# A change to a kernel

A Trainium2 kernel in raw Bass. Each change is traced through the code before it is run; then its result is given, and at the end why.

## The inputs

The reference program's inputs, by name, type and shape:

~~~text
x: float32 [64, 32, 512]
cond_128: float32 [64, 128]
fside_S_0: float32 [32]
L0_cond_W0: float32 [128, 128]
L0_cond_b0: float32 [128]
L0_cond_W1: float32 [128, 128]
L0_cond_b1: float32 [128]
L0_cond_W2: float32 [128, 8]
L0_cond_b2: float32 [8]
L0_cond_weight: float32 [8, 32, 32, 1]
L0_cond_bias_k: float32 [8, 32]
L0_attn_in_proj_w: float32 [10304, 512]
L0_attn_conv_weight: float32 [6144, 4]
L0_attn_conv_bias: float32 [6144]
L0_attn_dt_bias: float32 [64]
L0_attn_A_log: float32 [64]
L0_attn_D: float32 [64]
L0_attn_norm_weight: float32 [4096]
L0_attn_out_proj_w: float32 [512, 4096]
L0_cond2_weight: float32 [32, 8, 9]
L0_cond2_c_weight: float32 [32, 128]
L0_ffn_weight: float32 [512, 512]
L0_ffn_bias: float32 [512]
L0_ffn_centroids: float32 [64, 512]
L0_ffn_assignments: int32 [512]
~~~

## The kernel

This version passes the check below. Parts that the changes do not touch are left out, as marked.

~~~python
from contextlib import ExitStack
import concourse.bass as bass
from concourse import mybir
from concourse.alu_op_type import AluOpType as ALU
F32 = mybir.dt.float32
FR = mybir.dt.float32r
I32 = mybir.dt.int32
ACT = mybir.ActivationFunctionType
AX = mybir.AxisListType
NT = 16
NS = 32
XP = 520
RW = 3
RO = 2
C_ID, C_U, C_GM, C_WM, C_ONE, C_R, C_V, C_B4, C_T16, C_IOTA, C_END = 0, 128, 256, 384, 512, 640, 768, 800, 804, 820, 821
P_CW, P_CB, P_D, P_NW, P_B0, P_B1, P_DTB, P_AL, P_FS, P_END = 0, 192, 240, 272, 304, 305, 306, 307, 308, 309
GELU_IN = 128 + 128 + 64 + 8
class Queue:
    def __init__(self, book, step=1):
        self.items, self.book = [], book
    def wait(self, kind, key):
        self.items.append(("wait", kind, key))
    def op(self, fn, kind=None, key=None, step=1):
        if kind is not None:
            events = self.book.setdefault(kind, {})
            assert key not in events, (kind, key)
            events[key] = (len(events) + 1) * step
        self.items.append(("op", fn, kind, step))
    def emit(self, eng, sems):
        seen = {}
        for it in self.items:
            if it[0] == "wait":
                v = self.book[it[1]][it[2]]
                if seen.get(it[1], 0) < v:
                    eng.wait_ge(sems[it[1]], v)
                    seen[it[1]] = v
            else:
                ins = it[1](eng)
                if it[2] is not None:
                    ins.then_inc(sems[it[2]], it[3])
def adaln_attn_ffn_kernel(nc, x, emb, gin, b2, wbank, biask, w_in, w_dt, w_out, prm, cst, cw4, ctxw,
                          w_ffn, b_ffn, asg, x2s, out):
    ctx = ExitStack()
    with ctx:
        def sb(name, shape, dt=F32):
            return ctx.enter_context(nc.sbuf_tensor(name, shape, dt))
        acc = sb("acc", [128, NT, XP])
        xh = sb("xh", [128, 4, 1024], FR)
        xl = sb("xl", [128, 4, 1024], FR)
# ... lines 50 to 54 left out
        yl = sb("yl", [128, 2, 512], FR)
# ... lines 56 to 59 left out
        al = sb("al", [128, 8, 64], FR)
# ... lines 61 to 83 left out
        rs = sb("rs", [128, 4])
        mh = sb("mh", [128, 2])
        C = sb("C", [128, C_END])
        P = sb("P", [128, P_END])
        AW = sb("AW", [128, NT, 32])
        agb = sb("agb", [64, 32])
        bd = sb("bd", [128, 128])
        ab = sb("ab", [64, 128])
        sm = sb("sm", [64, 64])
        scol = sb("scol", [128, 2])
        gin_t = y[:, 0, 0:GELU_IN]
        w4 = sb("w4", [128, 3, 32])
        cxb = sb("cxb", [128, NT])
        s4 = sb("s4", [128, 8])
        pmx = sb("pmx", [128, 64])
        ex = sb("ex", [128, 2, 64])
        PS = ctx.enter_context(nc.psum_tensor("PS", [128, 8, 512], F32))
        PP, PT, PG, PY, PO = (0, 1), 2, 3, (4, 5), (6, 7)
# ... lines 102 to 104 left out
        f = lambda a: a.bitcast(F32)
        def bc(a, *shape):
            return a.to_broadcast(list(shape))
        sp.op(lambda e: e.dma_start(gin_t, gin), "ld_g", 0, 16)
# ... lines 109 to 121 left out
        def load_w(u, m):
            q = 10 * u + m
            if q >= RW:
                qq = q - RW
                sp.wait("w_lo", (qq // 10, qq % 10))
                sp.wait("w_hi", (qq // 10, qq % 10))
            sp.op(lambda e: e.dma_start(rw[:, q % RW, :], w_in[(10 * (u % 8) + m)]), f"ld_w{q % RW}", (u, m), 16)
        def load_o(u, j):
            q = 4 * u + j
            if q >= RO:
                qq = q - RO
                sp.wait("o_lo", (qq // 4, qq % 4))
                sp.wait("o_hi", (qq // 4, qq % 4))
            sp.op(lambda e: e.dma_start(ro[:, q % RO, :], w_out[4 * (u % 8) + j]), f"ld_o{q % RO}", (u, j), 16)
        def split_w_hi(u, m):
            q = 10 * u + m
            act.wait(f"ld_w{q % RW}", (u, m))
            if u >= 1:
                act.wait("proj", (2 * u - 1, m))
            act.op(lambda e: e.copy(wh[:, m, :], rw[:, q % RW, :]), "w_hi", (u, m))
        def split_w_lo(u, m):
            q = 10 * u + m
            pool.wait("w_hi", (u, m))
            pool.op(lambda e: e.tensor_tensor(wl[:, m, :], rw[:, q % RW, :], f(wh[:, m, :]), ALU.subtract), "w_lo", (u, m))
        def split_o_hi(u, j):
            q, c = 4 * u + j, P_NW + 4 * (u % 8) + j
            act.wait(f"ld_o{q % RO}", (u, j))
            if u >= 1:
                act.wait("O", (2 * u - 1, 3))
            act.op(lambda e: e.mul(oh[:, j, :], ro[:, q % RO, :], P[:, c:c + 1]), "o_hi", (u, j))
        def split_o_lo(u, j):
            q, c = 4 * u + j, P_NW + 4 * (u % 8) + j
            dve.wait("o_hi", (u, j))
            dve.op(lambda e: e.scalar_tensor_tensor(out=ol[:, j, :], in0=ro[:, q % RO, :], scalar=P[:, c:c + 1],
                                                    in1=f(oh[:, j, :]), op0=ALU.mult, op1=ALU.subtract), "o_lo", (u, j))
# ... lines 157 to 181 left out
        dve.op(lambda e: e.tensor_tensor(lg, PS[0:64, PT, 0:8], b2t, ALU.add), "sx", 0)
        dve.wait("sx", 0)
        dve.op(lambda e: e.tensor_reduce(nm1, lg, AX.X, ALU.max, negate=True), "sx", 1)
        act.wait("sx", 1)
        act.op(lambda e: e.activation(eb, lg, ACT.Exp, bias=nm1, accum_out=sm1), "sxe", 0)
        dve.wait("sxe", 0)
        dve.op(lambda e: e.reciprocal(rc1, sm1), "sx", 2)
        dve.wait("sx", 2)
        dve.op(lambda e: e.tensor_scalar(att, eb, rc1, None, ALU.mult), "sx", 3)
        dve.wait("sx", 3)
        attx = cb[0:64, 1, 0:128].rearrange("p (t k) -> p t k", t=16)
        dve.op(lambda e: e.tensor_tensor(attx, bc(att.rearrange("p (o k) -> p o k", o=1), 64, 16, 8),
                                         bc(C[0:64, C_T16:C_T16 + 16].rearrange("p (t o) -> p t o", o=1), 64, 16, 8),
                                         ALU.mult), "sx", 4)
        pe.wait("sx", 4)
        pe.wait("ld_bk", 0)
        pe.op(lambda e: e.matmul(PS[:, PY[0], 0:128], C[0:64, C_R:C_R + 128], cb[0:64, 1, 0:128], start=True, stop=True), "mix", 0)
        pe.op(lambda e: e.transpose(PS[0:8, PY[1], 0:64], att, C[0:64, C_ID:C_ID + 64]), "mix", 1)
        attr = big[:, 4096:4224].rearrange("p (t k) -> p t k", t=16)
        attT = pb[0:8, 1, 64:128]
        dve.wait("mix", 0)
        dve.op(lambda e: e.tensor_copy(big[:, 4096:4224], PS[:, PY[0], 0:128]), "mx", 0)
        dve.wait("mix", 1)
        dve.op(lambda e: e.tensor_copy(attT, PS[0:8, PY[1], 0:64]), "mx", 1)
        pe.wait("mx", 1)
        pe.op(lambda e: e.matmul(PS[0:64, PG, 64:96], attT, bkt, start=True, stop=True), "mix", 2)
        dve.wait("mix", 2)
        dve.op(lambda e: e.tensor_copy(agb[:, :], PS[0:64, PG, 64:96]), "mx", 2)
        dve.wait("ld_wb", 0)
        dve.wait("mx", 0)
        for c in range(4):
            tmp = big[:, 1024 * c:1024 * c + 1024].rearrange("p (t o k) -> p t o k", t=4, o=32)
            dve.op(lambda e, c=c, tmp=tmp: e.tensor_tensor(
                tmp, bc(attr[:, 4 * c:4 * c + 4, :].rearrange("p t (o k) -> p t o k", o=1), 128, 4, 32, 8),
                bc(wb.rearrange("p (u o) k -> p u o k", u=1), 128, 4, 32, 8), ALU.mult), "mxa", c)
            dve.wait("mxa", c)
            dve.op(lambda e, c=c, tmp=tmp: e.tensor_reduce(AW[:, 4 * c:4 * c + 4, :], tmp, AX.X, ALU.add), "aw", c)
        dve.wait("ld_c4", 0)
        dve.op(lambda e: e.tensor_tensor(w4[:, :, :].rearrange("p q o -> p (q o)"), y[:, 1, 0:96], C[:, C_WM:C_WM + 96],
                                         ALU.mult), "w4", 0)
        pe.wait("ld_cx", 0)
        pe.wait("mx", 0)
        pe.op(lambda e: e.matmul(PS[:, PY[0], 128:192], yq[:, 0:128], eT, start=True, stop=True), "cx", 0)
        cxt = yq[:, 128:192].rearrange("p (t b) -> p t b", b=4)
        dve.wait("cx", 0)
        dve.op(lambda e: e.tensor_tensor(cxt, PS[:, PY[0], 128:192].rearrange("p (t b) -> p t b", b=4),
                                         bc(C[:, C_B4:C_B4 + 4].rearrange("p (o b) -> p o b", o=1), 128, 16, 4), ALU.mult),
               "cxm", 0)
        dve.wait("cxm", 0)
        dve.op(lambda e: e.tensor_reduce(yq[:, 192:208], cxt, AX.X, ALU.add), "cxm", 1)
        dve.wait("cxm", 1)
        dve.op(lambda e: e.tensor_scalar(cxb[:, :], yq[:, 192:208], P[:, P_FS:P_FS + 1], None, ALU.add), "cxm", 2)
        dve.wait("ld_p", 0)
        dve.op(lambda e: e.tensor_scalar(s4[64:128, 0:1], P[64:128, P_AL:P_AL + 1], 80.0, None, ALU.min), "al", 0)
        act.wait("al", 0)
        act.op(lambda e: e.activation(s4[64:128, 1:2], s4[64:128, 0:1], ACT.Exp), "rate", 0)
        dve.wait("rate", 0)
        dve.wait("sc", 3)
        dve.op(lambda e: e.tensor_scalar(scol[64:128, 0:1], s4[64:128, 1:2], -1.0, None, ALU.mult), "al", 1)
        act.wait("ld_wd", 0)
        act.op(lambda e: e.copy(wdh[:, :], cb[:, 0, :]), "wd", 0)
        dve.wait("wd", 0)
        dve.op(lambda e: e.tensor_tensor(wdl[:, :], cb[:, 0, :], f(wdh[:, :]), ALU.subtract), "wdl", 0)
        def X_dve(T):
            if T >= 1:
                dve.wait("X", T - 1)
            dve.wait("aw", T // 4)
            dve.op(lambda e: e.tensor_tensor(
                bd[:, :].rearrange("p (b o) -> p b o", b=4), bc(AW[:, T:T + 1, :], 128, 4, 32),
                bc(C[:, C_B4:C_B4 + 4].rearrange("p (b o) -> p b o", o=1), 128, 4, 32), ALU.mult), "bd", T)
            dve.wait("mx", 2)
            dve.op(lambda e: e.tensor_tensor(
                ab[:, :].rearrange("p (b o) -> p b o", b=4), bc(agb[:, :].rearrange("p (u o) -> p u o", u=1), 64, 4, 32),
                bc(C[0:64, C_ID + 4 * T:C_ID + 4 * T + 4].rearrange("p (b o) -> p b o", o=1), 64, 4, 32), ALU.mult), "ab", T)
        def X_pe(T, free):
            pe.wait("bd", T)
            pe.wait("ab", T)
            pe.wait(f"ld_x{T // 4}", 0)
            for w in free:
                pe.wait(*w)
            for k in range(4):
                pe.op(lambda e, k=k: e.matmul(PS[:, PT, 128 * k:128 * k + 128], acc[:, T, 4 + 128 * k:132 + 128 * k],
                                              bd[:, :], start=True, stop=False))
                fn = lambda e, k=k: e.matmul(PS[:, PT, 128 * k:128 * k + 128], C[0:64, C_ONE:C_ONE + 128], ab[:, :],
                                             start=False, stop=True)
                pe.op(fn, "X", T) if k == 3 else pe.op(fn)
        def X_split(T, dst_h=None):
            a = 128 * (T % 8)
            src = PS[:, PT, :].rearrange("p (k t) -> p k t", k=4)
            act.wait("X", T)
            act.op(lambda e: e.copy(xh[:, :, a:a + 128], src), "xh", T)
            dve.wait("xh", T)
            dve.op(lambda e: e.tensor_tensor(xl[:, :, a:a + 128], src, f(xh[:, :, a:a + 128]), ALU.subtract), "xl", T)
        def D_pe(b):
            a = 512 * (b % 2)
            pe.wait("wd", 0)
            pe.wait("wdl", 0)
            pe.wait("xl", 4 * b + 3)
            n = 0
            for k in range(4):
                for w, v in ((wdh, xh), (wdh, xl), (wdl, xh)):
                    fn = lambda e, k=k, w=w, v=v, n=n: e.matmul(PS[:, PT, :], w[:, 128 * k:128 * k + 128], v[:, k, a:a + 512],
                                                                start=(n == 0), stop=(n == 11))
                    pe.op(fn, "D", b) if n == 11 else pe.op(fn)
                    n += 1
        v0, v1, v2, v3 = y[:, 0, :], y[:, 1, :], yq[:, :], yg[:, :]
        def D_chain(b, n=None):
            st = [0]
            def step(fn):
                dve.op(fn, "dch", (b, st[0]))
                dve.wait("dch", (b, st[0]))
                st[0] += 1
            act.wait("D", b)
            if b == 0:
                act.wait("cx", 0)
                act.wait("cxm", 2)
                act.wait("w4", 0)
            if b >= 1:
                act.wait("DT", b - 1)
            if n is not None and n >= 1:
                act.wait("yl", (n - 1, 3))
                act.wait("ys1", (n - 1, 3))
            act.op(lambda e: e.activation(v0, PS[:, PT, :], ACT.Identity, bias=P[:, P_DTB:P_DTB + 1]), "dv", b)
            dve.wait("dv", b)
            step(lambda e: e.scalar_tensor_tensor(out=v1, in0=v0, scalar=-1.0, in1=v0, op0=ALU.mult, op1=ALU.min))
            act.wait("dch", (b, 0))
            act.op(lambda e: e.activation(v2, v1, ACT.Exp), "de", b)
            dve.wait("de", b)
            step(lambda e: e.tensor_scalar(v1, v2, 2.0, None, ALU.add))
            step(lambda e: e.reciprocal(v3, v1))
            step(lambda e: e.tensor_tensor(v1, v2, v3, ALU.mult))
            step(lambda e: e.tensor_tensor(v2, v1, v1, ALU.mult))
            step(lambda e: e.tensor_scalar(v3, v2, 1.0 / 17.0, None, ALU.mult))
            for c in (15, 13, 11, 9, 7, 5, 3):
                step(lambda e, c=c: e.scalar_tensor_tensor(out=v3, in0=v3, scalar=1.0 / c, in1=v2, op0=ALU.add, op1=ALU.mult))
            step(lambda e: e.scalar_tensor_tensor(out=v3, in0=v3, scalar=1.0, in1=v1, op0=ALU.add, op1=ALU.mult))
            step(lambda e: e.tensor_scalar(v1, v0, 0.0, None, ALU.max))
            step(lambda e: e.scalar_tensor_tensor(out=v3, in0=v3, scalar=2.0, in1=v1, op0=ALU.mult, op1=ALU.add))
            dve.wait("al", 1)
            dve.op(lambda e: e.tensor_scalar(v1, v3, scol[:, 0:1], scol[:, 1:2], ALU.mult, ALU.max), "dsp", b)
        def DT_pe(b, free):
            pe.wait("dsp", b)
            pe.wait("dv", b)
            for w in free:
                pe.wait(*w)
            for i in range(4):
                fn = lambda e, i=i: e.transpose(PS[:, PO[0], 128 * i:128 * i + 128], v1[:, 128 * i:128 * i + 128], ident)
                pe.op(fn, "DT", b) if i == 3 else pe.op(fn)
        def DT_split(b):
            a = 4 * (b % 2)
            src = PS[:, PO[0], :].rearrange("p (i c) -> p i c", i=4)
            act.wait("DT", b)
            act.op(lambda e: e.copy(dtt[:, a:a + 4, :], src[:, :, 0:64]), "dtt", b)
            act.op(lambda e: e.copy(ah[:, a:a + 4, :], src[:, :, 64:128]), "ah", b)
            dve.wait("ah", b)
            dve.op(lambda e: e.tensor_tensor(al[:, a:a + 4, :], src[:, :, 64:128], f(ah[:, a:a + 4, :]), ALU.subtract), "alo", b)
        shared = [("mx", 2)]
        def who(n):
            return n // 16, (n % 16) // 2, n % 2
        def proj(n, m):
# ... lines 342 to 344 left out
            pe.wait("w_lo", (u, m))
            pe.wait("xl", 4 * (2 * half + tb) + 3)
            if q >= 2:
                pe.wait("ev", divmod(q - 2, 10))
# ... lines 349 to 356 left out
        def evac(n, m):
# ... lines 358 to 361 left out
            if m < 6:
                z = 6 * n + m
                if z >= 2:
                    act.wait("tap", (*divmod(z - 2, 6), 2))
                    act.wait("silu", divmod(z - 2, 6))
                c = 6 * g + m
                if z == 0:
                    act.wait("mx", 1)
                    act.wait("aw", 3)
                    act.wait("mix", 2)
                if z == 1 or z == 0:
                    act.wait("wdl", 0)
                act.op(lambda e: e.copy(pb[:, z % 2, :], PS[:, bank, :]), "pc", (n, m))
                act.op(lambda e: e.activation(cb[:, z % 2, :], PS[:, bank, :], ACT.Identity, bias=P[:, P_CB + c:P_CB + c + 1],
                                              scale=P[:, P_CW + 4 * c + 3:P_CW + 4 * c + 4]), "ev", (n, m))
            else:
                if n >= 1:
                    act.wait("yg", (n - 1, 3))
                act.op(lambda e: e.activation(gate[:, m - 6, :], PS[:, bank, :], ACT.Silu), "ev", (n, m))
        def taps(n, m):
            half, g, tb = who(n)
# ... lines 383 to 406 left out
        def xsd_op(n, j):
            half, g, tb = who(n)
            act.wait("silu", (n, 2 + j))
            if n >= 1:
                act.wait("y", (n - 1, 3))
            c = P_D + 4 * g + j
            act.op(lambda e: e.mul(xsd[:, j, :], xs[:, j, :], P[:, c:c + 1]), "xsd", (n, j))
        def av(n):
            half, g, tb = who(n)
            b = 2 * half + tb
            pool.wait("dtt", b)
            pool.wait("ah", b)
            pool.wait("alo", b)
            if n >= 1:
                pool.wait("O", (n - 1, 3))
            for src, dst, kind in ((ah, avh, "avh"), (al, avl, "avl")):
                pool.op(lambda e, src=src, dst=dst: e.tensor_tensor(
                    dst.rearrange("p (i h t) -> p i h t", i=4, h=8),
                    bc(f(src[:, 4 * tb:4 * tb + 4, 8 * g:8 * g + 8]).rearrange("p i (h o) -> p i h o", o=1), 128, 4, 8, 32),
                    bc(C[:, C_V:C_V + 32].rearrange("p (a b t) -> p a b t", a=1, b=1), 128, 4, 8, 32), ALU.mult), kind, n)
        def seg(n):
            pe.wait("avh", n)
            pe.wait("avl", n)
            pe.wait("uf", 0)
            if n == 0:
                pe.wait("alo", 0)
            for r in range(2):
                if n >= 1:
                    pe.wait("acc", (n - 1, 2 + r))
                pe.op(lambda e, r=r: e.matmul(PS[:, PO[r], :], uf[:, :], avh[:, 512 * r:512 * r + 512], start=True, stop=False))
                pe.op(lambda e, r=r: e.matmul(PS[:, PO[r], :], uf[:, :], avl[:, 512 * r:512 * r + 512], start=False, stop=True),
                      "seg", (n, r))
        def expo(n):
            for r in range(2):
                act.wait("seg", (n, r))
                if n >= 1:
                    act.wait("M", (n - 1, 3))
                act.op(lambda e, r=r: e.activation(Lt[:, 512 * r:512 * r + 512], PS[:, PO[r], :], ACT.Exp), "L", (n, r))
        def A(n, i):
            z, a = 4 * n + i, 128 * i
            if i == 0 and n in block_at:
                pe.wait("dv", block_at[n])
            for m in range(6):
                pe.wait("silu", (n, m))
# ... lines 451 to 459 left out
            pe.op(lambda e: e.matmul(PS[:, PG, 128 * (i % 2):128 * (i % 2) + 128], Bs[:, a:a + 128], Cs[:, a:a + 128],
                                     start=True, stop=True), "G", (n, i))
        def A_dve(n, i):
            half, g, tb = who(n)
            z, r = 4 * n + i, i % 2
            dve.wait("T", (n, i))
            dve.wait("dtt", 2 * half + tb)
            if z >= 2:
                dve.wait("Y", divmod(z - 2, 4))
            dve.op(lambda e: e.tensor_tensor(
                dtx[:, r, :].rearrange("p (h c) -> p h c", h=8), PS[:, PT, :].rearrange("p (h c) -> p h c", h=8),
                bc(dtt[:, 4 * tb + i, 8 * g:8 * g + 8].rearrange("p (h o) -> p h o", o=1), 128, 8, 64), ALU.mult), "dtx", (n, i))
            dve.wait("G", (n, i))
            if z >= 2:
                dve.wait("M", divmod(z - 2, 4))
            dve.op(lambda e: e.tensor_tensor(gmt[:, r, :], PS[:, PG, 128 * r:128 * r + 128], C[:, C_GM:C_GM + 128], ALU.mult),
                   "Gm", (n, i))
        def M_dve(n, i):
            r = i % 2
            if i >= 2 or n >= 1:
                dve.wait("Y", divmod(4 * n + i - 2, 4))
            dve.wait("L", (n, i // 2))
            dve.wait("Gm", (n, i))
            dve.op(lambda e: e.tensor_tensor(
                Mb[:, r], bc(Lt[:, 256 * i:256 * i + 256].rearrange("p (h o t) -> p h o t", h=8, o=1), 128, 8, 4, 32),
                bc(gmt[:, r, :].rearrange("p (o q t) -> p o q t", o=1, q=4), 128, 8, 4, 32), ALU.mult), "M", (n, i))
        def Y(n, i):
            z, r = 4 * n + i, i % 2
            pe.wait("M", (n, i))
            pe.wait("dtx", (n, i))
            if z >= 2:
                pe.wait("y", divmod(z - 2, 4))
            for h in range(8):
                c = 64 * (h % 2)
                fn = lambda e, h=h, c=c: e.matmul(PS[c:c + 64, PY[r], 128 * (h // 2):128 * (h // 2) + 128],
                                                  dtx[:, r, 64 * h:64 * h + 64], Mb[:, r, h], start=True, stop=True)
                pe.op(fn, "Y", (n, i)) if h == 7 else pe.op(fn)
        def y_dve(n, i):
            z, r, a = 4 * n + i, i % 2, 128 * i
            dve.wait("Y", (n, i))
            for j in range(4):
                dve.wait("xsd", (n, j))
            if n in block_at and i == 0:
                dve.wait("DT", block_at[n])
            if z == 0:
                dve.wait("DT", 0)
            if z >= 2:
                dve.wait("yq", divmod(z - 2, 4))
                dve.wait("yg", divmod(z - 2, 4))
            dve.op(lambda e: e.tensor_tensor(y[:, r, :].rearrange("p (j t) -> p j t", j=4),
                                             PS[:, PY[r], :].rearrange("p (j t) -> p j t", j=4),
                                             xsd[:, :, a:a + 128], ALU.add), "y", (n, i))
            dve.wait("y", (n, i))
            for m in range(6, 10):
                dve.wait("ev", (n, m))
            if z >= 1:
                dve.wait("yl", divmod(z - 1, 4))
            dve.op(lambda e: e.tensor_tensor(yg[:, :].rearrange("p (j t) -> p j t", j=4),
                                             y[:, r, :].rearrange("p (j t) -> p j t", j=4),
                                             gate[:, :, a:a + 128], ALU.mult), "yg", (n, i))
        def y_act(n, i):
            z, r = 4 * n + i, i % 2
            act.wait("y", (n, i))
            if n in block_at and i == 0:
                act.wait("dsp", block_at[n])
            if z >= 1:
                act.wait("ys1", divmod(z - 1, 4))
            act.op(lambda e: e.activation(yq[:, :], y[:, r, :], ACT.Square), "yq", (n, i))
            act.wait("yg", (n, i))
            act.wait("seg", (n, 1))
            if z >= 2:
                act.wait("O", divmod(z - 2, 4))
            act.op(lambda e: e.copy(yh[:, r, :], yg[:, :]), "yh", (n, i))
        def y_pool(n, i):
            z, r = 4 * n + i, i % 2
            pool.wait("yq", (n, i))
            if z >= 1:
                pool.wait("ys2", divmod(z - 1, 4))
            pool.op(lambda e: e.tensor_tensor(ysum[:, :], yq[:, 0:256], yq[:, 256:512], ALU.add), "ys1", (n, i))
            pool.wait("ys1", (n, i))
            if z >= 2:
                pool.wait("S", divmod(z - 2, 4))
            pool.op(lambda e: e.tensor_tensor(yss[:, r, :], ysum[:, 0:128], ysum[:, 128:256], ALU.add), "ys2", (n, i))
            pool.wait("yh", (n, i))
            pool.op(lambda e: e.tensor_tensor(yl[:, r, :], yg[:, :], f(yh[:, r, :]), ALU.subtract), "yl", (n, i))
        def S(n, i):
            z, r = 4 * n + i, i % 2
            pe.wait("ys2", (n, i))
            pe.wait(*shared[0])
            shared[0] = ("var", (n, i))
            pe.op(lambda e: e.matmul(PS[:, PG, 256 + 128 * r:384 + 128 * r], yss[:, r, :], C[:, C_ONE:C_ONE + 128],
                                     start=True, stop=True), "S", (n, i))
        def rstd_dve(n, i):
            z, r = 4 * n + i, i % 2
            dve.wait("S", (n, i))
            if z >= 4:
                dve.wait("rs", divmod(z - 4, 4))
            dve.op(lambda e: e.tensor_scalar(vr[:, i:i + 1], PS[:, PG, 256 + 128 * r:257 + 128 * r], 1.0 / 512.0, 1e-5,
                                             ALU.mult, ALU.add), "var", (n, i))
        def rstd_pool(n, i):
            z = 4 * n + i
            pool.wait("var", (n, i))
            pool.wait("sc", 3)
            if z >= 4:
                pool.wait("acc", divmod(z - 4, 4))
            pool.op(lambda e: e.tensor_tensor(rs[:, i:i + 1], vr[:, i:i + 1], mh[:, 0:1], ALU.pow), "rs", (n, i))
        def O(n, i):
            z, r, u = 4 * n + i, i % 2, n // 2
            pe.wait("yh", (n, i))
            pe.wait("yl", (n, i))
            pe.wait("o_lo", (u, 3))
            if i < 2:
# ... lines 572 to 575 left out
            if z >= 2:
                pe.wait("acc", divmod(z - 2, 4))
            q = 0
            for j in range(4):
                for v, w in ((yh, oh), (yh, ol), (yl, oh)):
# ... lines 581 to 583 left out
                    q += 1
        def add_out(n, i):
            half, g, tb = who(n)
            T, r = 8 * half + 4 * tb + i, i % 2
            dve.wait("O", (n, i))
            dve.wait("rs", (n, i))
            dve.wait("X", T)
            if n >= 2 and g >= 1:
                dve.wait("acc", (n - 2, i))
            dve.op(lambda e: e.scalar_tensor_tensor(out=acc[:, T, 4:516], in0=PS[:, PO[r], :], scalar=rs[:, i:i + 1],
                                                    in1=acc[:, T, 4:516], op0=ALU.mult, op1=ALU.add), "acc", (n, i))
        for T in range(4):
            X_dve(T)
            X_pe(T, [("mix", 2), ("xl", T - 1)] if T else [("sx", 0)])
            X_split(T)
        D_pe(0)
        D_chain(0)
        for m in range(10):
            split_w_hi(0, m)
            split_w_lo(0, m)
        block_at = {0: 1, 15: 2, 16: 3}
        def X_tile(T, n):
            free = [("xl", T - 1), ("dv", (T - 1) // 4)] if T % 4 == 0 else [("xl", T - 1)]
            if n >= 1:
                free.append(("dtx", (n - 1, 3)))
            X_pe(T, free)
            X_split(T)
        def stage(n):
            real, prev = n < NS, n >= 1
            b = block_at.get(n)
            for m in range(10 if real else 6):
                if prev:
                    if m <= 1:
                        A_dve(n - 1, m + 2)
                        M_dve(n - 1, m + 2)
                    if m <= 3:
                        y_dve(n - 1, m)
                        y_act(n - 1, m)
                        y_pool(n - 1, m)
                    if 2 <= m <= 5:
                        rstd_dve(n - 1, m - 2)
                        rstd_pool(n - 1, m - 2)
                        add_out(n - 1, m - 2)
                if real:
                    if m == (6 if n == 0 else 5):
                        av(n)
                    if m == 8:
                        A_dve(n, 0)
                    if m == 9:
                        A_dve(n, 1)
                        M_dve(n, 0)
                        M_dve(n, 1)
                if b is not None and 2 <= m <= 5:
                    X_dve(4 * b + m - 2)
                if real:
# ... lines 639 to 653 left out
                    if n % 2 == 1 and n < NS - 1:
                        split_w_hi(n // 2 + 1, m)
                        split_w_lo(n // 2 + 1, m)
                if n == 0 and m == 1:
                    DT_pe(0, [])
                    DT_split(0)
                if b is not None:
                    if 2 <= m <= 5:
                        X_tile(4 * b + m - 2, n)
                    if m == 5:
                        D_pe(b)
                        D_chain(b, n)
                if prev:
                    if m <= 2:
                        Y(n - 1, m + 1)
                    if 1 <= m <= 4:
                        O(n - 1, m - 1)
                        S(n - 1, m - 1)
                if real:
                    if m == 7:
                        seg(n)
# ... lines 675 to 692 left out
        def last_acc(T):
            return ("acc", (16 * (T // 8) + 14 + (T // 4) % 2, T % 4))
        def store_x2(T):
            sp.wait(*last_acc(T))
            sp.wait("pad", 1)
            sp.op(lambda e: e.dma_start(x2s[T], acc[:, T, :]), f"sx{T // 4}", T, 16)
        def G_of(T):
            w = (wh, wl)[(T % 4) // 2][:, :, :].rearrange("p a b -> p (a b)").bitcast(F32)
            return w[:, 2068 * (T % 2):2068 * (T % 2) + 2068].rearrange("p (b c) -> p b c", b=4)
        def load_G(T):
            sp.wait(f"sx{T // 4}", 4 * (T // 4) + 3)
            if T < 4:
                sp.wait("proj", (end_n, 4 if T % 2 == 0 else 8))
            else:
                sp.wait("cv", T - 4)
            for j in range(4):
                src = bass.AP(x2s.tensor, T * 128 * XP + j, [[XP, 32], [32 * XP, 4], [1, 517]])
                sp.op(lambda e, j=j, src=src: e.dma_start(G_of(T)[32 * j:32 * j + 32], src), f"ld_G{T % 4}", (T, j), 16)
# ... lines 711 to 719 left out
        def x3_slot(f32r, T):
            return f32r[:, 2304 + 512 * (T % 3):2816 + 512 * (T % 3)]
# ... lines 722 to 750 left out
        for T in range(8, 12):
            store_x2(T)
        def weights2(k):
            act.wait(f"ld_f{k}", 0)
            act.wait("proj", (end_n, 9))
            act.op(lambda e: e.copy(fh[:, k, :], raws[k]), "fh", k)
            pool.wait("fh", k)
            pool.op(lambda e: e.tensor_tensor(fl[:, k, :], raws[k], f(fh[:, k, :]), ALU.subtract), "fl", k)
        def one_hot():
            dve.wait("ld_as", 0)
            dve.op(lambda e: e.tensor_copy(asf, asi), "oh0", 0)
            dve.wait("oh0", 0)
            dve.wait("M", (end_n, 3))
            dve.op(lambda e: e.tensor_scalar(ohf, asf, C[0:64, C_IOTA:C_IOTA + 1], None, ALU.is_equal), "oh1", 0)
            dve.op(lambda e: e.memset(pmx[:, :], 0.0), "pm", -1)
        spots = [big[:, 2048 + 512 * T:2560 + 512 * T] for T in range(14)] + [dtx[:, 0, :], dtx[:, 1, :]]
        qs = sb("qs", [128, NT])
        def conv2(T):
# ... lines 769 to 774 left out
            G = G_of(T)
# ... lines 776 to 780 left out
        def x3_act(T):
            act.wait("cv", T)
            if T >= 2:
                act.wait("xt", T - 2)
            else:
                act.wait("T", (end_n, 3))
            act.op(lambda e: e.activation(xs[:, T % 2, :], PS[:, PP[T % 2], :], ACT.Identity, bias=cxb[:, T:T + 1]), "x3", T)
        def turn(T):
            pe.wait("x3", T)
            if T >= 1:
                pe.wait("x3l", T - 1)
            else:
                pe.wait("dtx", (end_n, 3))
            for k in range(4):
                fn = lambda e, k=k: e.transpose(PS[:, PT, 128 * k:128 * k + 128], xs[:, T % 2, 128 * k:128 * k + 128], ident)
                pe.op(fn, "xt", T) if k == 3 else pe.op(fn)
        def x3_split(T):
            act.wait("xt", T)
            if T >= 3:
                act.wait("ff", T - 3)
            act.op(lambda e: e.copy(x3_slot(xhf, T), PS[:, PT, :]), "x3h", T)
            dve.wait("x3h", T)
            dve.op(lambda e: e.tensor_tensor(x3_slot(xlf, T), PS[:, PT, :], f(x3_slot(xhf, T)), ALU.subtract), "x3l", T)
        def ffn(T):
            banks = (PY, PO)[T % 2]
            pe.wait("x3l", T)
            pe.wait("fl", 3)
            if T >= 2:
                pe.wait("dn", (T - 2, 1))
            else:
                pe.wait("y" if T == 0 else "acc", (end_n, 3))
            for c in range(2):
                q = 0
                for k in range(4):
                    for v, w in ((xhf, fh), (xhf, fl), (xlf, fh)):
                        fn = lambda e, k=k, v=v, w=w, q=q, c=c: e.matmul(
                            PS[:, banks[c], 0:288], x3_slot(v, T)[:, 128 * k:128 * k + 128],
                            w[:, k, 288 * c:288 * c + 288], start=(q == 0), stop=(q == 11))
                        pe.op(fn, "ff", T) if (q == 11 and c == 1) else pe.op(fn)
                        q += 1
        def ffn_ops(T):
            r = T % 2
            banks = (PY, PO)[r]
            lgt = PS[:, banks[1], 224:288]
            nm, sx, rc = s4[:, 2 + r:3 + r], s4[:, 4 + r:5 + r], s4[:, 6 + r:7 + r]
            d = spots[T]
            dve.wait("ff", T)
            if T >= 1:
                dve.wait("fn", T - 1)
                dve.wait("q", T - 1)
            dve.op(lambda e: e.tensor_reduce(s4[:, 0:1], lgt, AX.X, ALU.max), "fm", T)
            dve.wait("fm", T)
            dve.op(lambda e: e.tensor_scalar(nm, s4[:, 0:1], -10.0, None, ALU.mult), "fn", T)
            act.wait("fn", T)
            if T >= 2:
                act.wait("pm", T - 2)
                act.wait("qm", T - 2)
            act.op(lambda e: e.activation(ex[:, r, :], lgt, ACT.Exp, bias=nm, scale=10.0, accum_out=sx), "se", T)
            dve.wait("ld_bf", 0)
            if T == 0:
                dve.wait("yh", (end_n, 3))
                dve.wait("Y", (end_n, 3))
            dve.op(lambda e: e.tensor_tensor(d[:, 0:288], PS[:, banks[0], 0:288], bB[:, 0:288], ALU.add), "dn", (T, 0))
            dve.wait("se", T)
            dve.op(lambda e: e.tensor_tensor(d[:, 288:512], PS[:, banks[1], 0:224], bB[:, 288:512], ALU.add), "dn", (T, 1))
            dve.op(lambda e: e.reciprocal(rc, sx), "frc", T)
            dve.wait("frc", T)
            dve.op(lambda e: e.tensor_scalar(ex[:, r, :], ex[:, r, :], rc, None, ALU.mult), "pp", T)
            dve.wait("pp", T)
            dve.wait("pm", T - 1)
            dve.op(lambda e: e.tensor_tensor(pmx[:, :], pmx[:, :], ex[:, r, :], ALU.max), "pm", T)
            dve.op(lambda e: e.tensor_reduce(s4[:, 1:2], ex[:, r, :], AX.X, ALU.max), "qm", T)
            dve.wait("qm", T)
            dve.op(lambda e: e.tensor_scalar(qs[:, T:T + 1], s4[:, 1:2], 0.01, None, ALU.is_gt), "q", T)
            dve.wait("q", T)
            dve.op(lambda e: e.scalar_tensor_tensor(out=d, in0=d, scalar=qs[:, T:T + 1], in1=acc[:, T, 4:516],
                                                    op0=ALU.mult, op1=ALU.add), "res", T)
        def second(step):
            if step < NT:
                conv2(step)
                x3_act(step)
            if 1 <= step <= NT:
                turn(step - 1)
                x3_split(step - 1)
            if 2 <= step <= NT + 1:
                ffn(step - 2)
                ffn_ops(step - 2)
            if step == 4:
                for T in range(12, 16):
                    store_x2(T)
            if step + 4 < NT:
                load_G(step + 4)
        for n in range(NS + 1):
            stage(n)
        for step in range(4, NT + 2):
            second(step)
        pe.wait("pm", NT - 1)
        pe.wait("x3l", NT - 1)
        pe.op(lambda e: e.transpose(PS[0:64, PT, 0:128], pmx[:, :], ident), "pt", 0)
        dve.wait("pt", 0)
        csel = gmt[0:64, 0, 0:128]
        dve.op(lambda e: e.tensor_reduce(sm[:, 40:41], PS[0:64, PT, 0:128], AX.X, ALU.max), "cs", 0)
        dve.wait("cs", 0)
        dve.op(lambda e: e.tensor_scalar(csel, bc(sm[:, 40:41], 64, 128), 0.01, None, ALU.is_gt), "cs", 1)
# ... lines 885 to 889 left out
        for T in range(NT):
            dve.wait("res", T)
            dve.wait(f"sx{T // 4}", 4 * (T // 4) + 3)
            dve.op(lambda e, T=T: e.copy_predicated(acc[:, T, 4:516], PS[:, PG, :].bitcast(I32), spots[T]), "fin", T)
            sp.wait("fin", T)
            sp.op(lambda e, T=T: e.dma_start(out[T], acc[:, T, 4:516]), "st", T, 16)
        sp.wait("st", NT - 1)
        sems = {k: ctx.enter_context(nc.semaphore("s_" + k)) for k in book}
        block = ctx.enter_context(nc.Block())
# ... lines 899 to 903 left out
def kernel(x, cond_128, fside_S_0, L0_cond_W0, L0_cond_b0, L0_cond_W1, L0_cond_b1, L0_cond_W2, L0_cond_b2,
# ... lines 905 to 910 left out
    A = np.asarray
# ... lines 912 to 915 left out
    b2 = np.tile(A(L0_cond_b2)[None, :], (64, 1))
    wbank = np.tile(A(L0_cond_weight)[..., 0].transpose(2, 1, 0).reshape(32, 256), (4, 1))
    wi = A(L0_attn_in_proj_w)
    def lay(rows):
        return wi[rows].T.reshape(4, 128, 128).transpose(1, 0, 2).reshape(128, 512)
# ... lines 921 to 934 left out
    dtb = np.tile(A(L0_attn_dt_bias), 2)[:, None]
    alog = np.tile(A(L0_attn_A_log), 2)[:, None]
    prm = cat([cwp, cbp, Dp, nw, A(L0_cond_b0)[:, None], A(L0_cond_b1)[:, None], dtb, alog, np.tile(A(fside_S_0), 4)[:, None]], axis=1)
# ... lines 938 to 955 left out
    wt = np.tile(w2.transpose(1, 2, 0), (4, 1, 1))
    cw4 = np.concatenate([np.stack([wt[:, j], wt[:, 4 + j], wt[:, 8]], axis=1) for j in range(4)]).reshape(128, 96)
    ctxw = np.tile(A(L0_cond2_c_weight).T, (1, 4))
    w_ffn = cat([A(L0_ffn_weight).T, A(L0_ffn_centroids).T], axis=1).reshape(4, 128, 576)
    b_ffn = np.tile(cat([A(L0_ffn_bias), np.zeros(64, np.float32)])[None, :], (128, 1))
    asg = np.tile(A(L0_ffn_assignments)[None, :], (64, 1))
# ... lines 962 to 965 left out
    for name, a in arrays.items():
        a = np.ascontiguousarray(a)
        maps[f"in_{name}"] = a
        args.append(nc.dram_tensor(f"in_{name}", a.shape, mybir.dt.from_np(a.dtype), kind="ExternalInput").ap())
    o = nc.dram_tensor("out_x", (16, 128, 512), F32, kind="ExternalOutput").ap()
    x2s = nc.dram_tensor("x2s", (16, 128, XP), F32, kind="Internal").ap()
# ... lines 972 to 975 left out
~~~

## The check

Each version is built for the chip and then run in the instruction-level simulator with its race detector on. The run must end, and the outputs must be finite and agree with the reference within bounds. A version can fail by a data race, a semaphore race, a deadlock, NaN or inf, wrong values, a read of memory that it has not written, or a refusal by the build. The simulator fills memory that was never written with NaN and refuses most reads of bytes that still belong to an earlier tile.

## Change 1, to the kernel above

~~~diff
--- before.py
+++ after.py
@@ -14,6 +14,7 @@
 RO = 2
 C_ID, C_U, C_GM, C_WM, C_ONE, C_R, C_V, C_B4, C_T16, C_IOTA, C_END = 0, 128, 256, 384, 512, 640, 768, 800, 804, 820, 821
 P_CW, P_CB, P_D, P_NW, P_B0, P_B1, P_DTB, P_AL, P_FS, P_END = 0, 192, 240, 272, 304, 305, 306, 307, 308, 309
+ATANH = (0.3333333366025886, 0.19999853166420317, 0.14296178984803795, 0.10853288028800023, 0.11612164156967222)
 GELU_IN = 128 + 128 + 64 + 8
 class Queue:
     def __init__(self, book, step=1):
@@ -87,8 +88,8 @@
         P = sb("P", [128, P_END])
         AW = sb("AW", [128, NT, 32])
         agb = sb("agb", [64, 32])
-        bd = sb("bd", [128, 128])
-        ab = sb("ab", [64, 128])
+        bd2 = sb("bd", [128, 2, 128])
+        ab2 = sb("ab", [64, 2, 128])
         sm = sb("sm", [64, 64])
         scol = sb("scol", [128, 2])
         gin_t = y[:, 0, 0:GELU_IN]
@@ -209,13 +210,14 @@
         dve.op(lambda e: e.tensor_copy(agb[:, :], PS[0:64, PG, 64:96]), "mx", 2)
         dve.wait("ld_wb", 0)
         dve.wait("mx", 0)
-        for c in range(4):
+        def mixing_weights(c):
             tmp = big[:, 1024 * c:1024 * c + 1024].rearrange("p (t o k) -> p t o k", t=4, o=32)
             dve.op(lambda e, c=c, tmp=tmp: e.tensor_tensor(
                 tmp, bc(attr[:, 4 * c:4 * c + 4, :].rearrange("p t (o k) -> p t o k", o=1), 128, 4, 32, 8),
                 bc(wb.rearrange("p (u o) k -> p u o k", u=1), 128, 4, 32, 8), ALU.mult), "mxa", c)
             dve.wait("mxa", c)
             dve.op(lambda e, c=c, tmp=tmp: e.tensor_reduce(AW[:, 4 * c:4 * c + 4, :], tmp, AX.X, ALU.add), "aw", c)
+        mixing_weights(0)
         dve.wait("ld_c4", 0)
         dve.op(lambda e: e.tensor_tensor(w4[:, :, :].rearrange("p q o -> p (q o)"), y[:, 1, 0:96], C[:, C_WM:C_WM + 96],
                                          ALU.mult), "w4", 0)
@@ -242,32 +244,36 @@
         act.op(lambda e: e.copy(wdh[:, :], cb[:, 0, :]), "wd", 0)
         dve.wait("wd", 0)
         dve.op(lambda e: e.tensor_tensor(wdl[:, :], cb[:, 0, :], f(wdh[:, :]), ALU.subtract), "wdl", 0)
+        def X_bank(T):
+            return (PT, PO[0], PO[1], PY[1])[T] if T < 4 else PT
         def X_dve(T):
-            if T >= 1:
-                dve.wait("X", T - 1)
+            bd, ab = bd2[:, T % 2, :], ab2[:, T % 2, :]
+            if T >= 2:
+                dve.wait("X", T - 2)
             dve.wait("aw", T // 4)
             dve.op(lambda e: e.tensor_tensor(
-                bd[:, :].rearrange("p (b o) -> p b o", b=4), bc(AW[:, T:T + 1, :], 128, 4, 32),
+                bd.rearrange("p (b o) -> p b o", b=4), bc(AW[:, T:T + 1, :], 128, 4, 32),
                 bc(C[:, C_B4:C_B4 + 4].rearrange("p (b o) -> p b o", o=1), 128, 4, 32), ALU.mult), "bd", T)
             dve.wait("mx", 2)
             dve.op(lambda e: e.tensor_tensor(
-                ab[:, :].rearrange("p (b o) -> p b o", b=4), bc(agb[:, :].rearrange("p (u o) -> p u o", u=1), 64, 4, 32),
+                ab.rearrange("p (b o) -> p b o", b=4), bc(agb[:, :].rearrange("p (u o) -> p u o", u=1), 64, 4, 32),
                 bc(C[0:64, C_ID + 4 * T:C_ID + 4 * T + 4].rearrange("p (b o) -> p b o", o=1), 64, 4, 32), ALU.mult), "ab", T)
         def X_pe(T, free):
+            bd, ab, bank = bd2[:, T % 2, :], ab2[:, T % 2, :], X_bank(T)
             pe.wait("bd", T)
             pe.wait("ab", T)
             pe.wait(f"ld_x{T // 4}", 0)
             for w in free:
                 pe.wait(*w)
             for k in range(4):
-                pe.op(lambda e, k=k: e.matmul(PS[:, PT, 128 * k:128 * k + 128], acc[:, T, 4 + 128 * k:132 + 128 * k],
-                                              bd[:, :], start=True, stop=False))
-                fn = lambda e, k=k: e.matmul(PS[:, PT, 128 * k:128 * k + 128], C[0:64, C_ONE:C_ONE + 128], ab[:, :],
+                pe.op(lambda e, k=k: e.matmul(PS[:, bank, 128 * k:128 * k + 128], acc[:, T, 4 + 128 * k:132 + 128 * k],
+                                              bd, start=True, stop=False))
+                fn = lambda e, k=k: e.matmul(PS[:, bank, 128 * k:128 * k + 128], C[0:64, C_ONE:C_ONE + 128], ab,
                                              start=False, stop=True)
                 pe.op(fn, "X", T) if k == 3 else pe.op(fn)
         def X_split(T, dst_h=None):
             a = 128 * (T % 8)
-            src = PS[:, PT, :].rearrange("p (k t) -> p k t", k=4)
+            src = PS[:, X_bank(T), :].rearrange("p (k t) -> p k t", k=4)
             act.wait("X", T)
             act.op(lambda e: e.copy(xh[:, :, a:a + 128], src), "xh", T)
             dve.wait("xh", T)
@@ -286,39 +292,46 @@
                     n += 1
         v0, v1, v2, v3 = y[:, 0, :], y[:, 1, :], yq[:, :], yg[:, :]
         def D_chain(b, n=None):
-            st = [0]
+            count = [0]
             def step(fn):
-                dve.op(fn, "dch", (b, st[0]))
-                dve.wait("dch", (b, st[0]))
-                st[0] += 1
-            act.wait("D", b)
-            if b == 0:
-                act.wait("cx", 0)
-                act.wait("cxm", 2)
-                act.wait("w4", 0)
-            if b >= 1:
-                act.wait("DT", b - 1)
-            if n is not None and n >= 1:
-                act.wait("yl", (n - 1, 3))
-                act.wait("ys1", (n - 1, 3))
-            act.op(lambda e: e.activation(v0, PS[:, PT, :], ACT.Identity, bias=P[:, P_DTB:P_DTB + 1]), "dv", b)
-            dve.wait("dv", b)
-            step(lambda e: e.scalar_tensor_tensor(out=v1, in0=v0, scalar=-1.0, in1=v0, op0=ALU.mult, op1=ALU.min))
-            act.wait("dch", (b, 0))
-            act.op(lambda e: e.activation(v2, v1, ACT.Exp), "de", b)
-            dve.wait("de", b)
-            step(lambda e: e.tensor_scalar(v1, v2, 2.0, None, ALU.add))
-            step(lambda e: e.reciprocal(v3, v1))
-            step(lambda e: e.tensor_tensor(v1, v2, v3, ALU.mult))
-            step(lambda e: e.tensor_tensor(v2, v1, v1, ALU.mult))
-            step(lambda e: e.tensor_scalar(v3, v2, 1.0 / 17.0, None, ALU.mult))
-            for c in (15, 13, 11, 9, 7, 5, 3):
-                step(lambda e, c=c: e.scalar_tensor_tensor(out=v3, in0=v3, scalar=1.0 / c, in1=v2, op0=ALU.add, op1=ALU.mult))
-            step(lambda e: e.scalar_tensor_tensor(out=v3, in0=v3, scalar=1.0, in1=v1, op0=ALU.add, op1=ALU.mult))
-            step(lambda e: e.tensor_scalar(v1, v0, 0.0, None, ALU.max))
-            step(lambda e: e.scalar_tensor_tensor(out=v3, in0=v3, scalar=2.0, in1=v1, op0=ALU.mult, op1=ALU.add))
-            dve.wait("al", 1)
-            dve.op(lambda e: e.tensor_scalar(v1, v3, scol[:, 0:1], scol[:, 1:2], ALU.mult, ALU.max), "dsp", b)
+                if count[0]:
+                    dve.wait("dch", (b, count[0] - 1))
+                dve.op(fn, "dch", (b, count[0]))
+                count[0] += 1
+            def first():
+                act.wait("D", b)
+                if b == 0:
+                    act.wait("cx", 0)
+                    act.wait("cxm", 2)
+                    act.wait("w4", 0)
+                else:
+                    act.wait("DT", b - 1)
+                    if n >= 1:
+                        act.wait("yl", (n - 1, 3))
+                        act.wait("ys1", (n - 1, 3))
+                act.op(lambda e: e.activation(v0, PS[:, PT, :], ACT.Identity, bias=P[:, P_DTB:P_DTB + 1]), "dv", b)
+                dve.wait("dv", b)
+                step(lambda e: e.scalar_tensor_tensor(out=v1, in0=v0, scalar=-1.0, in1=v0, op0=ALU.mult, op1=ALU.min))
+                act.wait("dch", (b, 0))
+                act.op(lambda e: e.activation(v2, v1, ACT.Exp), "de", b)
+                act.op(lambda e: e.activation(v0, v0, ACT.Relu), "dre", b)
+                dve.wait("de", b)
+            def last():
+                dve.wait("al", 1)
+                dve.wait("dch", (b, count[0] - 1))
+                dve.op(lambda e: e.tensor_scalar(v1, v3, scol[:, 0:1], scol[:, 1:2], ALU.mult, ALU.max), "dsp", b)
+            def plus_max():
+                dve.wait("dre", b)
+                step(lambda e: e.scalar_tensor_tensor(out=v3, in0=v3, scalar=2.0, in1=v0, op0=ALU.mult, op1=ALU.add))
+            fns = [lambda e: e.tensor_scalar(v1, v2, 2.0, None, ALU.add),
+                   lambda e: e.reciprocal(v3, v1),
+                   lambda e: e.tensor_tensor(v1, v2, v3, ALU.mult),
+                   lambda e: e.tensor_tensor(v2, v1, v1, ALU.mult),
+                   lambda e: e.tensor_scalar(v3, v2, ATANH[4], None, ALU.mult)]
+            fns += [lambda e, c=c: e.scalar_tensor_tensor(out=v3, in0=v3, scalar=c, in1=v2, op0=ALU.add, op1=ALU.mult)
+                    for c in ATANH[3::-1]]
+            fns.append(lambda e: e.scalar_tensor_tensor(out=v3, in0=v3, scalar=1.0, in1=v1, op0=ALU.add, op1=ALU.mult))
+            return [first] + [lambda fn=fn: step(fn) for fn in fns] + [plus_max, last]
         def DT_pe(b, free):
             pe.wait("dsp", b)
             pe.wait("dv", b)
@@ -368,6 +381,7 @@
                 if z == 0:
                     act.wait("mx", 1)
                     act.wait("aw", 3)
+                    act.wait("wd", 0)
                     act.wait("mix", 2)
                 if z == 1 or z == 0:
                     act.wait("wdl", 0)
@@ -594,11 +608,17 @@
                                                     in1=acc[:, T, 4:516], op0=ALU.mult, op1=ALU.add), "acc", (n, i))
         for T in range(4):
             X_dve(T)
-            X_pe(T, [("mix", 2), ("xl", T - 1)] if T else [("sx", 0)])
+            X_pe(T, [("mx", 1)] if T else [("sx", 0)])
             X_split(T)
+        for c in range(1, 4):
+            mixing_weights(c)
         D_pe(0)
-        D_chain(0)
-        for m in range(10):
+        for m in range(3):
+            split_w_hi(0, m)
+            split_w_lo(0, m)
+        for go in D_chain(0):
+            go()
+        for m in range(3, 10):
             split_w_hi(0, m)
             split_w_lo(0, m)
         block_at = {0: 1, 15: 2, 16: 3}
@@ -611,19 +631,24 @@
         def stage(n):
             real, prev = n < NS, n >= 1
             b = block_at.get(n)
-            for m in range(10 if real else 6):
+            chain = []
+            for m in range(10 if real else 7):
+                for _ in range(4 if m < 9 else len(chain)):
+                    if chain:
+                        chain.pop(0)()
                 if prev:
-                    if m <= 1:
-                        A_dve(n - 1, m + 2)
-                        M_dve(n - 1, m + 2)
+                    if 2 <= m <= 5:
+                        rstd_dve(n - 1, m - 2)
+                        rstd_pool(n - 1, m - 2)
                     if m <= 3:
                         y_dve(n - 1, m)
                         y_act(n - 1, m)
                         y_pool(n - 1, m)
-                    if 2 <= m <= 5:
-                        rstd_dve(n - 1, m - 2)
-                        rstd_pool(n - 1, m - 2)
-                        add_out(n - 1, m - 2)
+                    if m <= 1:
+                        A_dve(n - 1, m + 2)
+                        M_dve(n - 1, m + 2)
+                    if 3 <= m <= 6:
+                        add_out(n - 1, m - 3)
                 if real:
                     if m == (6 if n == 0 else 5):
                         av(n)
@@ -662,7 +687,7 @@
                         X_tile(4 * b + m - 2, n)
                     if m == 5:
                         D_pe(b)
-                        D_chain(b, n)
+                        chain.extend(D_chain(b, n))
                 if prev:
                     if m <= 2:
                         Y(n - 1, m + 1)
@@ -865,14 +890,14 @@
             if 2 <= step <= NT + 1:
                 ffn(step - 2)
                 ffn_ops(step - 2)
-            if step == 4:
+            if step == 5:
                 for T in range(12, 16):
                     store_x2(T)
             if step + 4 < NT:
                 load_G(step + 4)
         for n in range(NS + 1):
             stage(n)
-        for step in range(4, NT + 2):
+        for step in range(5, NT + 2):
             second(step)
         pe.wait("pm", NT - 1)
         pe.wait("x3l", NT - 1)
~~~

### Trace

1. Hunks in order.
   - Constants: ATANH gets five coefficients.
   - `bd`/`ab` become two-slot tensors.
   - The AW loop becomes `mixing_weights(c)`; only c=0 stays in place.
   - X tiles 0 to 3 use banks 2, 6, 7 and 5, and slot T%2.
   - `D_chain` becomes a list of closures, with a Relu in place on `v0` ("dre") and a shorter polynomial.
   - `evac` gains a wait on "wd".
   - Preamble: X waits become `("mx", 1)`, mixing 1 to 3 moves after the X tiles, and three weight splits precede D_chain(0).
   - `stage`: chain pops are added, the tail stage gets 7 trips, rstd and y move before A/M, and add_out(i) moves from m=i+2 to m=i+3.
   - The chain is queued at m=5.
   - `second`: the stores of T=12..15 move to step 5, and the loop after the stages starts at 5.

2. Slots of bd2/ab2. T=0 writes slot 0 and T=1 writes slot 1. T=2 rewrites slot 0 behind `dve.wait("X", T - 2)`, which is X 0, the last reader. T=15 waits X 13. Sizes are [128,2,128] and [64,2,128], so `bd` is [128,128] and its rearrange is legal. Growth is 1 KiB per partition.

3. Banks of the first X tiles. T=3 writes bank 5, which held mix 1. Its reader is "mx" 1, and PE waits ("mx", 1) from T=1 on. T=1 and T=2 take banks 6 and 7. The earlier conditioning lines are partly left out, so their use of those banks is not visible. Do later writers of banks 5 to 7 wait for the reads? D_pe(0) waits ("xl", 3) on PE, and DVE counts xl 0..3 in order, each after its xh. DT_pe(0), seg(0) and Y(0,1) all follow on PE. Bank 2 for D(0) is covered by the same wait.

4. Mixing weights after X. Tiles 0 to 3 need `("aw", 0)`, which is issued before them. Tiles 4 to 7 wait aw 1, issued before stage 0. Could `tmp` in big[:, 1024:4096] or `wb` be overwritten now that D(0) no longer follows aw 3? The place of `wb` is left out. The printed ACT writes before evac(0,0) are xh, wh and y/yq. evac(0,0) waits ("aw", 3) before writing pb/cb. No printed line shows a clash. On Pool, av(0) waits dtt 0, which is behind dsp 0 on DVE and therefore behind aw 3.

5. D_chain data. `dv` writes v0. DVE waits dv and writes v1 as dch 0. ACT waits (b,0), then Exp writes v2 and Relu rewrites v0. Relu reads v0 from an earlier ACT op; its completion is known through dch 0, which followed `dve.wait("dv", b)`. The DVE read of v0 in dch 0 is also finished. `step` now waits the previous count before each op, so reciprocal waits for v1, and so on. `plus_max` waits dre. `last` waits the final dch, then writes v1. Every dependency inside the chain is waited for.

6. Chain timing. Its length is 1 + 5 + 4 + 1 + 2 = 13. It is queued at m=5 and popped 4 at m=6, 4 at m=7, 4 at m=8 and 1 at m=9, so it is empty inside the stage. For b=2, n=15, `first` at m=6 makes DVE wait dv 2, hence D 2, placed on PE at m=5. PE entries before that need acc(14,1) at most (O(14,3) at m=4), and add_out(14,1) is on DVE at m=4. No cycle there. The polynomial has t at most 1/3. The coefficients resemble a minimax set for atanh(t)/t: 0.33333, 0.2, 0.14296, 0.1085, 0.1161. The last is raised to absorb the tail. Values look sound.

7. Reordering in a middle stage, n=5, pieces of stage 4.
   - DVE m=0: y(4,0) waits Y(4,0), whose place on PE is left out. Then dtx/M(4,2).
   - m=1: y(4,1) needs Y(4,1), on PE at m=0, with M(4,1) from the previous m=9.
   - m=2: var(4,0) needs S(4,0), on PE at m=1.
   - m=3: add_out(4,0) needs O(4,0) from m=1 and gives acc(4,0) to O(4,2), which PE has at m=3.
   - m=4: acc(4,1) serves O(4,3).
   - m=6: acc(4,3), before seg(5) at m=7, which waits ("acc", (4, 3)).

   Printed lines give no cycle in a real stage.

8. PG bank. S waits `shared[0]`, the last registered reader; S(4,1) waits var(4,0). The waits name keys rather than positions, so moving DVE reads does not open a collision. The matching lines in A are left out.

9. The tail stage, n=32. It now runs m=0..6, and add_out(31,3) is recorded at m=6. Which work of `second` is recorded inside this stage? The call is in omitted lines. The bounds are printed, however: before, the explicit loop began at step 4 and the tail stage had m=0..5, so steps 0 to 3 were recorded by then, step 3 no later than m=5. Those omitted lines do not change. Now the loop begins at 5, so step 4 must come from the added m=6. That makes the placement per m, with step 3 still at m at most 5; the natural reading is step m-2.

10. Step 3 in detail. `second(3)` calls ffn(1) and ffn_ops(1).
    - ffn(1) on PE has T<2, so it takes `pe.wait("y" if T == 0 else "acc", (end_n, 3))`. This is acc(31,3) if end_n is the last stage, as its use in `("proj", (end_n, 9))` indicates. It guards banks 6 and 7.
    - ffn_ops(1) on DVE begins with `dve.wait("ff", T)`, ff 1, recorded at m at most 5.
    - The op that increments acc(31,3) is on the same DVE queue, recorded at m=6 by `if 3 <= m <= 6: add_out(n - 1, m - 3)`, after that wait.

    So DVE stops at ff 1, PE stops at acc(31,3) before the matmuls that give ff 1, and the DVE add that would release PE is behind the stopped wait. Before the change, add_out(31,3) was at m=5, ahead of step 3 in the same trip. `emit` writes waits in queue order, so nothing lets the add pass.

11. Could the count already be met? acc has one increment per add, 128 in all, and (31,3) is the 128th. Only 127 are ahead of the wait, so `wait_ge` at 128 cannot pass. ffn(0) at step 2 waits y(31,3), recorded at m=3 ahead of it, and is not affected.

12. Stores. Those of T=12..15 at step 5 precede load_G(9), and load_G(12) at step 8 waits sx3. The order on SP is sound, though the T=15 store also needs acc(31,3).

13. Weighing. The buffers, banks and chain hold on the printed lines. The delayed add_out(31,3) forms a two-queue cycle with ffn(1) and ffn_ops(1) on every schedule. The remaining doubt is the omitted call of `second` and the value of `end_n`, both strongly bounded by printed lines. The forecast is a hang near the end of the run, with PE and DVE waiting on each other.

Verdict before the run: it deadlocks (chance of passing: 8 in 100).

### Result

The version deadlocked.

~~~text
DeadlockException: Deadlock detected!
simulate(): machine quiescent with 43 timeline(s) still parked — deadlock:
  core 0 I-10681: parked on SemWait { wait: SyncWait { sync_type: semaphore, id: 195, ant_name: Some("s_acc"), wait_mode: sem_ge_imm, wait_value: Some(128), wait_reg: None }, receive_overhead_ns: 29 }
  core 0 I-10698:
~~~

## Trying a fix

Step 10 found this fault. The parked `s_acc` wait at 128 matches its `pe.wait` for acc(31,3), the 128th add by step 11. The message names no engine and is cut after I-10698. The tail must record that add before step 3, as before the change.

~~~diff
--- before.py
+++ after.py
@@ -648,6 +648,7 @@
                         A_dve(n - 1, m + 2)
                         M_dve(n - 1, m + 2)
-                    if 3 <= m <= 6:
-                        add_out(n - 1, m - 3)
+                    lag = 3 if real else 2
+                    if lag <= m <= lag + 3:
+                        add_out(n - 1, m - lag)
                 if real:
                     if m == (6 if n == 0 else 5):
~~~

Real stages keep the later add. In the tail add_out(31,3) falls at m=5, likely ahead of `second(3)`, so acc reaches 128 before DVE waits for ff 1. Its inputs O(31,3), at m=4, and rs(31,3), earlier in m=5, do not depend on step 3. Step 4 must already be recorded at m=6, since a missing "cv" key would have stopped the build. A race or value error behind the deadlock is the remaining risk. Chance of passing: 77 in 100.

The patched version passed the check.

The run confirms that recording the tail's adds one trip earlier cures the fault (no chip run). It gives up the later place of four adds; only (31,3) needed moving. The other 124 keep it. `store_x2(15)` on SP also waits for acc(31,3), but it stands behind `load_G(8)`, whose wait for cv 4 depends on `second(4)`, recorded after step 3. The forecast's 'missing "cv" key' is wrong: without `second(4)`, `turn(4)` would lack the "x3" key. "Likely ahead" was a guess at left-out lines.

## Why change 1 failed

The rule comes from the code: `emit` issues a queue's waits and ops in list order, so DVE cannot reach an add recorded behind a wait that depends on it. Before the change, `if 2 <= m <= 5` gave the protection.

A chip would hang too (not run): the Trainium skill's page "Debugging Trainium Hangs" lists unsatisfiable semaphore waits as a cause of a hang.

The trace in hindsight. The forecast before the run was right. Step 10 decided it, with step 11's count. Step 4 is false where it says "The printed ACT writes before evac(0,0) are xh, wh and y/yq": the printed code also has ACT write `eb`, `s4[64:128, 1:2]` and `wdh` there. This does not touch the verdict. Steps 9 and 10 rested on the left-out call of `second` and on `end_n`; the result and the repair support both readings. Steps 3, 4, 7 and 8 also left places to unseen lines; the patched version keeps those parts, apart from the place of the tail's adds, so the check met no fault in them. The trace named no second fault.

To carry over. When an op is moved later in a hand-ordered queue, check in every trip, the final ones included, that no wait now recorded ahead of it on that queue depends, directly or through other engines, on the op's own increment.
